# A change to a kernel

A Trainium2 kernel in Tile. Each change is traced through the code before it is run; then its result is given, and at the end why.

## The inputs

The reference program's inputs, by name, type and shape:

~~~text
x: float32 [8, 256, 1024]
ctx_4096: float32 [8, 256, 1024]
L0_attn_w_qkv: float32 [1024, 1536]
L0_attn_w_o: float32 [1024, 1024]
L0_xattn_Wq: float32 [1024, 1024]
L0_xattn_bq: float32 [1024]
L0_xattn_Wk: float32 [1024, 1024]
L0_xattn_bk: float32 [1024]
L0_ffn_qweight: int32 [8, 1024, 32]
L0_ffn_lut4: float32 [1024, 16]
L0_ffn_lut8: float32 [1024, 256]
L0_ffn_bias: float32 [1024]
~~~

## The kernel

This version passes the check below.

~~~python
from contextlib import ExitStack
import concourse.bass as bass
import concourse.tile as tile
from concourse import mybir
from concourse.bass import ts
from concourse.masks import make_identity
from concourse._compat import with_exitstack
F32 = mybir.dt.float32
BF16 = mybir.dt.bfloat16
I32 = mybir.dt.int32
AF = mybir.ActivationFunctionType
ALU = mybir.AluOpType
AX = mybir.AxisListType
PSUM = bass.MemoryType.PSUM
P = 128
B, S, D = 8, 256, 1024
NT = B * S // P
KC = D // P
NST = S // P
HD = 32
NKV = 8
EPS = 1e-5
EST_T = 64.0
NEG = -3.0e38
ROPE_THETA = 10000.0
def run(steps):
    for _ in steps:
        pass
@with_exitstack
def decoder_layer(
    ctx: ExitStack,
    tc: tile.TileContext,
    x: bass.AP,
    x_t: bass.AP,
    c: bass.AP,
    c_t: bass.AP,
    w_q: bass.AP,
    w_kv: bass.AP,
    w_o: bass.AP,
    wq: bass.AP,
    wk: bass.AP,
    wk_t: bass.AP,
    bq: bass.AP,
    bk: bass.AP,
    qweight: bass.AP,
    lut4: bass.AP,
    lut8: bass.AP,
    f_bias: bass.AP,
    rope: bass.AP,
    bit: bass.AP,
    out: bass.AP,
):
    nc = tc.nc
    const = ctx.enter_context(tc.tile_pool(name="const", bufs=1))
    small = ctx.enter_context(tc.tile_pool(name="small", bufs=4))
    dram = ctx.enter_context(tc.tile_pool(name="dram", bufs=1, space=bass.MemoryType.DRAM))
    p_tp = ctx.enter_context(tc.tile_pool(name="p_tp", bufs=2, space=PSUM))
    def bank(pool, tag, bufs=None):
        return pool.tile([P, 512], F32, tag=tag, name=tag, bufs=bufs)
    ident = const.tile([P, P], F32, name="ident")
    make_identity(nc, ident)
    eps = const.tile([P, 1], F32, name="eps")
    nc.vector.memset(eps, EPS)
    ones = const.tile([P, 1], F32, name="ones")
    nc.vector.memset(ones, 1.0)
    causal = const.tile([P, S], F32, name="causal")
    nc.gpsimd.memset(causal, 0.0)
    nc.gpsimd.affine_select(
        out=causal,
        in_=causal,
        compare_op=ALU.is_ge,
        fill=NEG,
        base=P,
        pattern=[[-1, S]],
        channel_multiplier=1,
    )
    bqk = const.tile([P, 1], F32, name="bqk")
    wkq = const.tile([P, KC], F32, name="wkq")
    norms = const.tile([P, NT], F32, name="norms")
    m_d = dram.tile([KC, P, D + 2], F32, name="m_d")
    wr_d = dram.tile([KC, P, D], F32, name="wr_d")
    wf_d = dram.tile([2, 2, P, 4, 512], F32, name="wf_d")
    u_d = dram.tile([D], F32, name="u_d")
    q_d = [dram.tile([2, P, 4, S], F32, name=f"q_d{b}") for b in range(B)]
    k_d = [dram.tile([P, 2, S], F32, name=f"k_d{b}") for b in range(B)]
    v_d = [dram.tile([P, NST, NKV * HD], F32, name=f"v_d{b}") for b in range(B)]
    h1_d = [dram.tile([P, D], F32, name=f"h1_d{t}") for t in range(NT)]
    h2_d = [dram.tile([P, D], F32, name=f"h2_d{t}") for t in range(NT)]
    def left_side(eng, a11, a12, a21, a22, s1, s2, s3, s4):
        eng.tensor_tensor(s1, a21, a22, ALU.add)
        eng.tensor_tensor(s2, s1, a11, ALU.subtract)
        eng.tensor_tensor(s3, a11, a21, ALU.subtract)
        eng.tensor_tensor(s4, a12, s2, ALU.subtract)
        return [None, a11, a12, s4, a22, s1, s2, s3]
    def right_side(eng, b11, b12, b21, b22, t1, t2, t3, t4):
        eng.tensor_tensor(t1, b12, b11, ALU.subtract)
        eng.tensor_tensor(t2, b22, t1, ALU.subtract)
        eng.tensor_tensor(t3, b22, b12, ALU.subtract)
        eng.tensor_tensor(t4, b21, t2, ALU.subtract)
        return [None, b11, b21, b22, t4, t1, t2, t3]
    def winograd(pool, product, put, add, xbufs=None):
        xb = bank(pool, "x", xbufs)
        product(1, xb, True)
        put(0, 0, xb)
        yield
        zb = bank(pool, "z")
        product(2, zb, True)
        add(0, 0, zb)
        yield
        product(6, xb, False)
        put(0, 1, xb)
        yield
        zb = bank(pool, "z")
        product(5, zb, True)
        put(1, 1, zb)
        yield
        product(7, xb, False)
        add(1, 1, xb)
        yield
        product(3, zb, False)
        add(0, 1, zb)
        yield
        product(4, xb, False)
        put(1, 0, xb)
        yield
    def token_rows(a, w, n=512):
        def product(i, ps, start):
            for k in range(4):
                nc.tensor.matmul(
                    ps[:, :n],
                    lhsT=a[i][:, k, :],
                    rhs=w[i][:, k, :],
                    start=start and k == 0,
                    stop=k == 3,
                    skip_group_check=not start,
                )
        return product
    def weight_rows(w, t):
        def product(i, ps, start):
            for d in range(4):
                for k in range(4):
                    nc.tensor.matmul(
                        ps[:, ts(d, P)],
                        lhsT=w[i][:, k, ts(d, P)],
                        rhs=t[i][:, k, :],
                        start=start and d == 0 and k == 0,
                        stop=k == 3,
                        skip_group_check=True,
                    )
        return product
    def quads(pool, src, tag, width=512):
        t = [pool.tile([P, 4, width], F32, name=f"{tag}{i}", tag=f"{tag}{i}") for i in range(7)]
        for i in (0, 2, 1, 3):
            nc.sync.dma_start(t[i], src[i // 2, i % 2])
        return t
    def right_quads(eng, pool, src, tag, width=512):
        b11, b12, b21, b22, t1, t2, t4 = quads(pool, src, tag, width)
        return right_side(eng, b11, b12, b21, b22, t1, t2, b12, t4)
    def token_sides(side, pool, tag, t):
        s = pool.tile([P, 3, 4, P], F32, tag=tag, name=tag, bufs=1)
        low, high = slice(0, 4), slice(4, 8)
        sums = (s[:, 0], s[:, 1], t[:, 1, low], s[:, 2])
        if side is left_side:
            return side(nc.gpsimd, t[:, 0, low], t[:, 0, high], t[:, 1, low], t[:, 1, high], *sums)
        return side(nc.gpsimd, t[:, 0, low], t[:, 1, low], t[:, 0, high], t[:, 1, high], *sums)
    def transpose_rows(dst, srcs):
        for i, half in ((i, half) for i in range(len(srcs)) for half in range(2)):
            ps = bank(p_tp, "tp")
            for q in range(4):
                nc.tensor.transpose(ps[:, ts(q, P)], srcs[i][:, ts(4 * half + q, P)], ident)
            to = dst[:, i, 4 * half : 4 * half + 4, :].rearrange("p k s -> p (k s)")
            if half:
                nc.vector.tensor_copy(to, ps)
            else:
                nc.scalar.copy(to, ps)
    def layernorm(tiles):
        n = len(tiles)
        mv = small.tile([P, n, 2], F32, tag="mv", name="mv")
        for i, t in enumerate(tiles):
            st = small.tile([P, 2, 6], F32, tag="st", name="st")
            for half in range(2):
                nc.vector.bn_stats(st[:, half, :], t[:, ts(half, 512)])
            nc.vector.bn_aggr(mv[:, i, :], st.rearrange("p a b -> p (a b)"))
        sd = small.tile([P, n], F32, tag="sd", name="sd")
        nc.scalar.activation(sd, mv[:, :, 1], AF.Sqrt, bias=eps)
        rs = small.tile([P, n], F32, tag="rs", name="rs")
        nc.vector.reciprocal(rs, sd)
        for i, t in enumerate(tiles):
            nc.vector.tensor_scalar(
                t, t, mv[:, i, 0:1], rs[:, i : i + 1], op0=ALU.subtract, op1=ALU.mult
            )
    def dequant(pool, bits, planes, lut, width, bufs):
        leaves = 1 << (planes - 1)
        words = width // 32
        for oi in range(KC):
            qw = pool.tile([P, planes, D // 32], I32, tag="qw", name="qw", bufs=bufs)
            nc.sync.dma_start(qw, qweight[:planes, ts(oi, P), :].rearrange("b o w -> o b w"))
            lt = pool.tile([P, leaves, 2], F32, tag="lt", name="lt", bufs=bufs)
            nc.sync.dma_start(lt, lut[ts(oi, P), :].rearrange("o (k two) -> o k two", two=2))
            for i in range(0, D, width):
                m = pool.tile([P, planes, words, 32], I32, tag="m", name="m")
                nc.vector.tensor_tensor(
                    m,
                    qw[:, :, i // 32 : i // 32 + words, None].to_broadcast([P, planes, words, 32]),
                    bits[:, None, None, :].to_broadcast([P, planes, words, 32]),
                    ALU.bitwise_and,
                )
                m3 = m.rearrange("p b w s -> p b (w s)")
                t = pool.tile([P, leaves, width], F32, tag="t", name="t", bufs=bufs)
                nc.scalar.copy(t, lt[:, :, 0:1].to_broadcast([P, leaves, width]))
                nc.vector.copy_predicated(
                    t,
                    m3[:, 0:1, :].to_broadcast([P, leaves, width]),
                    lt[:, :, 1:2].to_broadcast([P, leaves, width]),
                )
                for lev in range(1, planes):
                    step = 1 << lev
                    n = leaves // step
                    nc.vector.copy_predicated(
                        t[:, 0::step, :],
                        m3[:, lev : lev + 1, :].to_broadcast([P, n, width]),
                        t[:, step // 2 :: step, :],
                    )
                nc.sync.dma_start(wr_d[oi, :, i : i + width], t[:, 0, :])
                yield
    def transpose_weights(pool, oi, put):
        row = pool.tile([P, D], F32, tag="row", name="row")
        nc.sync.dma_start(row, wr_d[oi])
        for half in range(2):
            tp = bank(p_tp, "tp")
            for q in range(4):
                nc.tensor.transpose(tp[:, ts(q, P)], row[:, ts(4 * half + q, P)], ident)
            put(tp, half)
    m_stack = ExitStack()
    m_pool = m_stack.enter_context(tc.tile_pool(name="m", bufs=1))
    third = (D + 2) // 3
    def weight_product():
        bq_bc = m_pool.tile([P, D], F32, name="bq_bc")
        nc.sync.dma_start(bq_bc, bq.partition_broadcast(P))
        wide = m_pool.tile([P, D], F32, tag="wide", name="wide")
        nc.sync.dma_start(wide, bk.partition_broadcast(P))
        nc.vector.tensor_tensor_reduce(
            wide, wide, bq_bc, 1.0, 0.0, op0=ALU.mult, op1=ALU.add, accum_out=bqk
        )
        for n in range(3):
            wk_n = m_pool.tile([P, KC, third], F32, tag="wk", name="wk", bufs=2)
            nc.sync.dma_start(wk_n, wk[n])
            for i in range(KC):
                wq_i = m_pool.tile([P, KC, P], F32, tag="wq", name="wq", bufs=2)
                nc.sync.dma_start(wq_i, wq[i])
                yield
                ps = bank(p2, "z")[:, :third]
                for k in range(KC):
                    nc.tensor.matmul(
                        ps,
                        lhsT=wq_i[:, k, :],
                        rhs=wk_n[:, k, :],
                        start=(k == 0),
                        stop=(k == KC - 1),
                    )
                m = m_pool.tile([P, third], F32, tag="m", name="m", bufs=2)
                nc.scalar.copy(m, ps)
                nc.sync.dma_start(m_d[i, :, ts(n, third)], m)
                if n == 2:
                    u = D - 2 * third
                    nc.sync.dma_start(u_d[ts(i, P)].rearrange("(p o) -> p o", o=1), m[:, u : u + 1])
                    wide = m_pool.tile([P, D], F32, tag="wide", name="wide")
                    nc.sync.dma_start(wide, wk_t[ts(i, P), :])
                    nc.vector.tensor_tensor_reduce(
                        wide, wide, bq_bc, 1.0, 0.0, op0=ALU.mult, op1=ALU.add,
                        accum_out=wkq[:, i : i + 1],
                    )
    dq = m_stack.enter_context(tc.tile_pool(name="dq", bufs=1))
    bits = dq.tile([P, 32], I32, name="bits")
    low = dequant(dq, bits, 4, lut4, 128, 2)
    def low_steps(n):
        for _ in range(n):
            next(low, None)
    def low_transposes(oi):
        def put(tp, half):
            stage = dq.tile([P, 4, P], F32, tag="stage", name="stage")
            nc.scalar.copy(stage.rearrange("p q o -> p (q o)"), tp)
            nc.sync.dma_start(wf_d[half, oi // 4, :, :, ts(oi % 4, P)], stage)
        transpose_weights(dq, oi, put)
    s1_stack = ExitStack()
    p1 = s1_stack.enter_context(tc.tile_pool(name="p1", bufs=2, space=PSUM))
    w_pool = s1_stack.enter_context(tc.tile_pool(name="wa", bufs=1, side="right"))
    f_pool = s1_stack.enter_context(tc.tile_pool(name="f", bufs=2, side="right"))
    def tokens_of(b):
        xt = f_pool.tile([P, NST, KC, P], F32, tag="xt", name="xt")
        for st, half in ((0, 0), (0, 1), (1, 1), (1, 0)):
            low_high = slice(4 * half, 4 * half + 4)
            nc.sync.dma_start(xt[:, st, low_high], x_t[b, :, st, low_high])
            if b == 0 and st == 0:
                nc.sync.dma_start(raw_q[2 * half], w_q[half, 0])
        return xt
    raw_q = [w_pool.tile([P, 4, 512], F32, name=f"wq{i}") for i in range(7)]
    xt_0 = tokens_of(0)
    nc.sync.dma_start(raw_q[1], w_q[0, 1])
    nc.sync.dma_start(raw_q[3], w_q[1, 1])
    b11, b12, b21, b22, t1, t2, t4 = raw_q
    w1q = right_side(nc.vector, b11, b12, b21, b22, t1, t2, b12, t4)
    w1kv = right_quads(nc.vector, w_pool, w_kv, "wkv", NKV * HD)
    nc.sync.dma_start(bits, bit)
    cs = f_pool.tile([P, NST, 48], F32, name="cs", bufs=1)
    nc.sync.dma_start(cs, rope.rearrange("(s p) a -> p s a", p=P))
    def rotate(acc, st, jn, to):
        n = HD * 4 * jn
        pairs = acc[:, :n].rearrange("p (r j i two) -> p r j i two", r=4, j=jn, two=2)
        order = "p (j r i two) -> p r j i two" if jn == 4 else "p (r j i two) -> p r j i two"
        ra = f_pool.tile([P, 512], F32, tag="ra", name="ra")
        rb = f_pool.tile([P, 512], F32, tag="rb", name="rb")
        pa, pb = (t[:, :n].rearrange(order, r=4, j=jn, two=2) for t in (ra, rb))
        cos, nsin, sin = (
            cs[:, st : st + 1, None, ts(i, 16)].to_broadcast([P, 4, jn, 16]) for i in range(3)
        )
        nc.vector.tensor_tensor(pa[..., 0], pairs[..., 0], cos, ALU.mult)
        nc.vector.tensor_tensor(pa[..., 1], pairs[..., 1], cos, ALU.mult)
        nc.vector.tensor_tensor(pb[..., 0], pairs[..., 1], nsin, ALU.mult)
        nc.vector.tensor_tensor(pb[..., 1], pairs[..., 0], sin, ALU.mult)
        nc.gpsimd.tensor_tensor(ra[:, :n], ra[:, :n], rb[:, :n], ALU.add)
        def turn():
            tp = bank(p_tp, "tp")
            for j in range(jn):
                nc.tensor.transpose(tp[:, ts(j, P)], ra[:, ts(j, P)], ident)
            tp = tp[:, :n].rearrange("p (j s) -> p j s", j=jn)
            nc.scalar.mul(to, tp, 1.0 / HD**0.5 if jn == 4 else 1.0)
        later.append(turn)
    later = []
    def front(b):
        xt = tokens_of(b) if b else xt_0
        a = token_sides(left_side, f_pool, "sx", xt)
        k_t = f_pool.tile([P, 2, S], F32, tag="k_t", name="k_t", bufs=1)
        v = f_pool.tile([P, NST, NKV * HD], F32, tag="v", name="v", bufs=1)
        q_t = [f_pool.tile([P, 4, S], F32, tag=f"q_t{jb}", name="q_t", bufs=1) for jb in range(2)]
        acc = {}
        def put_q(st, half, ps):
            acc[st, half] = f_pool.tile([P, 512], F32, tag="acc", name="acc", bufs=4)
            nc.scalar.copy(acc[st, half], ps)
            if (st, half) == (1, 0):
                finish_q(st, half)
        def add_q(st, half, ps):
            nc.vector.tensor_tensor(acc[st, half], ps, acc[st, half], ALU.add)
            finish_q(st, half)
        def finish_q(st, half):
            rotate(acc[st, half], st, 4, q_t[half][:, :, ts(st, P)])
        def put_kv(st, half, ps):
            n = NKV * HD
            if half:
                nc.scalar.copy(v[:, st, :], ps[:, :n])
                return
            acc[st] = f_pool.tile([P, 512], F32, tag="acc", name="acc", bufs=4)
            nc.scalar.copy(acc[st][:, :n], ps[:, :n])
            if st == 1:
                rotate(acc[st], st, 2, k_t[:, :, ts(st, P)])
        def add_kv(st, half, ps):
            n = NKV * HD
            to = v[:, st, :] if half else acc[st][:, :n]
            nc.vector.tensor_tensor(to, ps[:, :n], to, ALU.add)
            if not half:
                rotate(acc[st], st, 2, k_t[:, :, ts(st, P)])
        yield from winograd(p1, token_rows(a, w1q), put_q, add_q)
        def keep_q():
            for jb in range(2):
                nc.sync.dma_start(q_d[b][jb], q_t[jb])
        later.append(keep_q)
        yield from winograd(p1, token_rows(a, w1kv, NKV * HD), put_kv, add_kv)
        def keep_kv():
            nc.sync.dma_start(k_d[b], k_t)
            nc.sync.dma_start(v_d[b], v)
        later.append(keep_kv)
    n = 0
    due = []
    for b in range(B):
        for _ in front(b):
            for f in due:
                f()
            due, later[:] = later[:], []
            n += 1
            if n % 3 == 0:
                low_steps(1)
    for f in due + later:
        f()
    s1_stack.close()
    w_pool = ctx.enter_context(tc.tile_pool(name="w", bufs=1, side="right"))
    o_stack = ExitStack()
    p2 = o_stack.enter_context(tc.tile_pool(name="p2", bufs=1, space=PSUM))
    o_pool = o_stack.enter_context(tc.tile_pool(name="o", bufs=2, side="right"))
    a_stack = ExitStack()
    a_pool = a_stack.enter_context(tc.tile_pool(name="a", bufs=2, side="right"))
    fetched = {}
    def fetch_qkv(b):
        k_t = a_pool.tile([P, 2, S], F32, tag="k_t", name="k_t")
        nc.sync.dma_start(k_t, k_d[b])
        q_t = []
        for jb in range(2):
            t = a_pool.tile([P, 4, S], F32, tag="q_t", name="q_t", bufs=3)
            nc.sync.dma_start(t, q_d[b][jb])
            q_t.append(t)
        v = a_pool.tile([P, NST, NKV * HD], F32, tag="v", name="v")
        nc.sync.dma_start(v, v_d[b])
        fetched[b] = q_t, k_t, v
    fetch_qkv(0)
    w2 = right_quads(nc.gpsimd, w_pool, w_o, "w")
    o_ts = {}
    class Visit:
        def __init__(self, b, jb, st, j0, nj):
            self.b, self.jb, self.st, self.j0, self.nj = b, jb, st, j0, nj
            self.nk = P * (st + 1)
        def scores(self):
            q_t, k_t, self.v = fetched[self.b]
            self.ps = [p2.tile([P, 2, 512], F32, tag=f"sc{i}", name="sc") for i in range(2)]
            for j in range(self.nj):
                for r in range(4):
                    rows = slice(HD * r, HD * r + HD)
                    nc.tensor.matmul(
                        self.ps[r // 2][:, r % 2, j * self.nk : (j + 1) * self.nk],
                        lhsT=q_t[self.jb][rows, self.j0 + j, ts(self.st, P)],
                        rhs=k_t[rows, self.jb, : self.nk],
                        start=True,
                        stop=True,
                    )
        def softmax(self):
            n, nk = 2 * self.nj, self.nk
            self.pr = []
            for half in range(2):
                pr = a_pool.tile([P, n, nk], F32, tag="pr", name="pr", bufs=4)
                nc.vector.tensor_tensor(
                    pr,
                    self.ps[half].rearrange("p r (j t) -> p (r j) t", t=nk),
                    causal[:, None, S - nk :].to_broadcast([P, n, nk]),
                    ALU.add,
                )
                nm = small.tile([P, n], F32, tag="nm", name="nm")
                nc.vector.tensor_reduce(nm, pr, AX.X, ALU.max, negate=True)
                sums = small.tile([P, n], F32, tag="sums", name="sums")
                for i in range(n):
                    nc.scalar.activation(
                        pr[:, i, :],
                        pr[:, i, :],
                        AF.Exp,
                        bias=nm[:, i : i + 1],
                        accum_out=sums[:, i : i + 1],
                    )
                rsum = small.tile([P, n], F32, tag="rsum", name="rsum")
                nc.vector.reciprocal(rsum, sums)
                nc.gpsimd.tensor_tensor(
                    pr, pr, rsum[:, :, None].to_broadcast([P, n, nk]), ALU.mult
                )
                self.pr.append(pr)
        def turn(self, half):
            st, nj = self.st, self.nj
            if half == 0:
                self.pt = a_pool.tile([P, st + 1, 4, nj, P], F32, tag="pt", name="pt")
            blocks = self.pr[half].rearrange("p n (k s) -> p (n k) s", s=P)
            for i in range(2):
                tp = bank(p_tp, "tp")
                for q in range(4):
                    nc.tensor.transpose(tp[:, ts(q, P)], blocks[:, 4 * i + q, :], ident)
                to = self.pt[:, :, 2 * half + i, :, :]
                src = tp.rearrange("p (j k s) -> p k j s", j=nj, k=st + 1)
                if st:
                    nc.scalar.copy(to, src)
                else:
                    nc.vector.tensor_copy(to, src)
        def values(self):
            b, st, nj = self.b, self.st, self.nj
            pv = bank(p_tp, "tp")[:, : nj * P]
            for kt in range(st + 1):
                for r in range(4):
                    nc.tensor.matmul(
                        pv[HD * r : HD * r + HD, :],
                        lhsT=self.v[:, kt, ts(4 * self.jb + r, HD)],
                        rhs=self.pt[:, kt, r, :, :],
                        start=(kt == 0),
                        stop=(kt == st),
                        tile_position=(0, HD * r),
                    )
            j = 4 * self.jb + self.j0
            nc.scalar.copy(o_ts[b][:, st, j : j + nj, :].rearrange("p k s -> p (k s)"), pv)
    def project(b):
        a = token_sides(left_side, o_pool, "so", o_ts.pop(b))
        tiles = []
        for st in range(NST):
            t = o_pool.tile([P, D], F32, tag="h", name="h", bufs=4)
            nc.sync.dma_start(t, x[ts(NST * b + st, P), :])
            tiles.append(t)
        def add(st, half, ps):
            to = tiles[st][:, ts(half, 512)]
            nc.vector.tensor_tensor(to, ps, to, ALU.add)
        yield from winograd(p2, token_rows(a, w2), add, add)
        layernorm(tiles)
        for st in range(NST):
            nc.sync.dma_start(h1_d[NST * b + st], tiles[st])
        yield
    product = weight_product()
    def products(n):
        for _ in range(n):
            next(product, None)
            yield
    def weights_turned(n):
        for _ in range(n):
            low_transposes(turned[0])
            turned[0] += 1
            yield
    turned = [0]
    mw = []
    def cross_weights():
        m_stack.close()
        pool = ctx.enter_context(tc.tile_pool(name="mq", bufs=1))
        quad = {}
        for kh, dh in ((0, 0), (0, 1), (1, 1), (1, 0)):
            quad[dh, kh] = t = pool.tile([P, 4, 512], F32, name=f"m{dh}{kh}")
            nc.sync.dma_start(
                t, m_d[4 * kh : 4 * kh + 4, :, ts(dh, 512)].rearrange("k p c -> p k c")
            )
        sums = [pool.tile([P, 4, 512], F32, name=f"ms{i}") for i in range(3)]
        a21 = quad[1, 0]
        mw.extend(
            left_side(
                nc.gpsimd, quad[0, 0], quad[0, 1], a21, quad[1, 1], sums[0], sums[1], a21, sums[2]
            )
        )
    ROUNDS = [(jb, *r) for jb in range(2) for r in ((0, 0, 4), (1, 0, 2), (1, 2, 2))]
    visits = [Visit(b, *r) for b in range(B) for r in ROUNDS]
    EACH = len(ROUNDS)
    LAG = 2
    todo = iter(())
    left, portions = 0, 1
    def fill():
        nonlocal left, portions
        n = -(-left // portions)
        for _ in range(n):
            next(todo, None)
        left, portions = left - n, portions - 1
    def chain(*its):
        for it in its:
            yield from it
    todo, left, portions = products(12), 12, 2 * (EACH + LAG)
    for k in range(len(visits) + LAG):
        b = k // EACH
        if k < len(visits):
            if k % EACH == 0:
                o_ts[b] = o_pool.tile([P, NST, KC, P], F32, tag="o_t", name="o_t")
            visits[k].scores()
        if k >= LAG:
            visits[k - LAG].values()
        if k >= EACH and k % EACH == LAG:
            run(todo)
            parts, left = [project(b - 1)], 8
            if b <= 4:
                parts.append(products(3 if b < 4 else 4))
                left += 3 if b < 4 else 4
            if 3 <= b <= 5:
                parts.append(weights_turned(3 if b < 5 else 2))
                left += 3 if b < 5 else 2
            todo, portions = chain(*parts), 2 * EACH
            if b == 3:
                assert next(low, None) is None
            if b == 6:
                cross_weights()
        if k < len(visits):
            visits[k].softmax()
            if k % EACH == 1 and b + 1 < B:
                fetch_qkv(b + 1)
        fill()
        if k % 2 == 0:
            low_steps(3)
        if 1 <= k <= len(visits):
            visits[k - 1].turn(0)
        fill()
        if 1 <= k <= len(visits):
            visits[k - 1].turn(1)
    run(todo)
    a_stack.close()
    s3_stack = ExitStack()
    c1_pool = s3_stack.enter_context(tc.tile_pool(name="c1", bufs=1))
    u_bc = c1_pool.tile([P, D], F32, name="u_bc")
    nc.sync.dma_start(u_bc, u_d.partition_broadcast(P))
    h = {}
    q2s = {}
    softs = {}
    def fetch_h(b):
        h[b] = []
        for st in range(NST):
            t = c1_pool.tile([P, D], F32, tag="h", name="h", bufs=6)
            nc.sync.dma_start(t, h1_d[NST * b + st])
            h[b].append(t)
    def q_project(b):
        h_t = c1_pool.tile([P, NST, KC, P], F32, tag="h_t", name="h_t")
        transpose_rows(h_t, h[b])
        t = token_sides(right_side, c1_pool, "th", h_t)
        q2 = c1_pool.tile([P, KC, S], F32, tag="q2", name="q2")
        q2s[b] = q2
        def put(dh, st, ps):
            to = q2[:, 4 * dh : 4 * dh + 4, ts(st, P)]
            bias = wkq[:, 4 * dh : 4 * dh + 4, None].to_broadcast([P, 4, P])
            nc.vector.tensor_tensor(to, ps.rearrange("p (d s) -> p d s", d=4), bias, ALU.add)
        def add(dh, st, ps):
            to = q2[:, 4 * dh : 4 * dh + 4, ts(st, P)]
            nc.vector.tensor_tensor(to, ps.rearrange("p (d s) -> p d s", d=4), to, ALU.add)
        return winograd(p3, weight_rows(mw, t), put, add, 2)
    def score(b):
        ct_b = c_pool.tile([P, KC, S], F32, tag="ct_b", name="ct_b")
        nc.sync.dma_start(ct_b, c_t[b])
        scale = 1.0 / D**0.5
        q2 = q2s.pop(b)
        softs[b] = []
        for st in range(NST):
            ps = bank(p3, "sc", 1)
            for d in range(KC):
                nc.tensor.matmul(
                    ps[:, :S],
                    lhsT=q2[:, d, ts(st, P)],
                    rhs=ct_b[:, d, :],
                    start=(d == 0),
                    stop=(d == KC - 1),
                )
            uh = c_pool.tile([P, D], BF16, tag="junk", name="uh")
            own = small.tile([P, 1], F32, tag="own", name="own")
            nc.vector.tensor_tensor_reduce(
                uh, h[b][st], u_bc, 1.0, bqk, op0=ALU.mult, op1=ALU.add, accum_out=own
            )
            nm = small.tile([P, 1], F32, tag="nm2", name="nm2")
            nc.vector.tensor_reduce(nm, ps[:, :S], AX.X, ALU.max)
            nc.vector.tensor_tensor(nm, nm, own, ALU.add)
            nc.vector.tensor_tensor(nm, own, nm, ALU.subtract)
            nc.vector.tensor_scalar(nm, nm, scale, None, ALU.mult)
            pr = c_pool.tile([P, S], F32, tag="pr2", name="pr2", bufs=2)
            sm = small.tile([P, 1], F32, tag="sm2", name="sm2")
            nc.scalar.activation(pr, ps[:, :S], AF.Exp, bias=nm, scale=scale, accum_out=sm)
            rsum = small.tile([P, 1], F32, tag="rs2", name="rs2")
            nc.vector.reciprocal(rsum, sm)
            softs[b].append((pr, rsum))
    def values(b):
        c_b = c_pool.tile([P, NST, D], F32, tag="c_b", name="c_b")
        nc.sync.dma_start(c_b, c[b].rearrange("(c p) d -> p c d", p=P))
        tiles = h[b]
        for st, (pr, rsum) in enumerate(softs.pop(b)):
            tp = bank(p_tp, "tp")
            for q in range(NST):
                nc.tensor.transpose(tp[:, ts(q, P)], pr[:, ts(q, P)], ident)
            pt = c_pool.tile([P, S], F32, tag="pt2", name="pt2", bufs=2)
            nc.scalar.copy(pt, tp[:, :S])
            for half in range(2):
                ps = bank(p3, "pv", 2)
                for q in range(NST):
                    nc.tensor.matmul(
                        ps,
                        lhsT=pt[:, ts(q, P)],
                        rhs=c_b[:, q, ts(half, 512)],
                        start=(q == 0),
                        stop=(q == NST - 1),
                    )
                to = tiles[st][:, ts(half, 512)]
                nc.vector.scalar_tensor_tensor(to, ps, rsum, to, op0=ALU.mult, op1=ALU.add)
        layernorm(tiles)
        for st in range(NST):
            nc.sync.dma_start(h2_d[NST * b + st], tiles[st])
    def feed_forward(b):
        tiles = h.pop(b)
        h_t = c_pool.tile([P, NST, KC, P], F32, tag="h_t2", name="h_t2")
        transpose_rows(h_t, tiles)
        a = token_sides(left_side, c_pool, "sf", h_t)
        for st, t in enumerate(tiles):
            sq = c_pool.tile([P, D], BF16, tag="junk", name="sq")
            i = NST * b + st
            nc.scalar.activation(sq, t, AF.Square, accum_out=norms[:, i : i + 1])
            nc.gpsimd.tensor_tensor(t, t, bias_bc, ALU.add)
        def add(st, half, ps):
            to = tiles[st][:, ts(half, 512)]
            nc.vector.tensor_tensor(to, ps, to, ALU.add)
        yield from winograd(p3, token_rows(a, wf), add, add, 2)
        layernorm(tiles)
        for st in range(NST):
            nc.sync.dma_start(out[ts(NST * b + st, P), :], tiles[st])
    fetch_h(0)
    run(project(B - 1))
    o_stack.close()
    p3 = s3_stack.enter_context(tc.tile_pool(name="p3", bufs=1, space=PSUM))
    c_pool = s3_stack.enter_context(tc.tile_pool(name="c", bufs=1, side="right"))
    bias_bc = c_pool.tile([P, D], F32, name="bias_bc")
    nc.sync.dma_start(bias_bc, f_bias.partition_broadcast(P))
    for i in range(B + 1):
        if i + 1 < B:
            fetch_h(i + 1)
        for n, _ in enumerate(q_project(i) if i < B else range(4)):
            if n == 3 and i > 0:
                values(i - 1)
        if i == 0:
            wf = right_quads(nc.gpsimd, w_pool, wf_d, "w")
        if i < B:
            score(i)
        if i > 0:
            run(feed_forward(i - 1))
    s3_stack.close()
    late = ctx.enter_context(tc.tile_pool(name="late", bufs=1))
    p4 = ctx.enter_context(tc.tile_pool(name="p4", bufs=2, space=PSUM))
    high = late.tile([P, NT], I32, name="high")
    nc.vector.tensor_scalar(high, norms, EST_T * EST_T, None, ALU.is_gt)
    most = late.tile([P, 1], F32, name="most")
    nc.vector.tensor_reduce(most, high, AX.X, ALU.max)
    ps = bank(p4, "mm")
    nc.tensor.matmul(ps[:1, :1], lhsT=most, rhs=ones, start=True, stop=True)
    count = late.tile([1, 1], I32, name="count")
    nc.vector.tensor_copy(count, ps[:1, :1])
    found = nc.values_load(count[:1, :1], min_val=0, max_val=P)
    with tc.If(found > 0):
        with tc.tile_pool(name="d", bufs=1, side="right") as d_pool:
            bits_h = d_pool.tile([P, 32], I32, name="bits_h")
            nc.sync.dma_start(bits_h, bit)
            bias_h = d_pool.tile([P, D], F32, name="bias_h")
            nc.sync.dma_start(bias_h, f_bias.partition_broadcast(P))
            wh = [d_pool.tile([P, D], F32, name=f"wh{k}") for k in range(KC)]
            def put(tp, half):
                for q in range(4):
                    nc.scalar.copy(wh[4 * half + q][:, ts(oi, P)], tp[:, ts(q, P)])
            run(dequant(d_pool, bits_h, 8, lut8, 64, 1))
            for oi in range(KC):
                transpose_weights(d_pool, oi, put)
            for t in range(NT):
                hh = d_pool.tile([P, D], F32, tag="hh", name="hh")
                nc.sync.dma_start(hh, h2_d[t])
                h_t = d_pool.tile([P, 1, KC, P], F32, tag="h_t", name="h_t")
                transpose_rows(h_t, [hh])
                nc.vector.tensor_tensor(hh, hh, bias_h, ALU.add)
                for half in range(2):
                    ps = bank(p4, "mm")
                    for k in range(KC):
                        nc.tensor.matmul(
                            ps,
                            lhsT=h_t[:, 0, k, :],
                            rhs=wh[k][:, ts(half, 512)],
                            start=(k == 0),
                            stop=(k == KC - 1),
                        )
                    to = hh[:, ts(half, 512)]
                    nc.vector.tensor_tensor(to, ps, to, ALU.add)
                layernorm([hh])
                y = d_pool.tile([P, D], F32, tag="y", name="y")
                nc.sync.dma_start(y, out[ts(t, P), :])
                nc.vector.copy_predicated(y, high[:, t : t + 1].to_broadcast([P, D]), hh)
                nc.sync.dma_start(out[ts(t, P), :], y)
def _rope_table(np):
    inv_freq = (1.0 / ROPE_THETA ** (np.arange(0, HD, 2, dtype=np.float32) / np.float32(HD))).astype(
        np.float32
    )
    angles = np.arange(S, dtype=np.float32)[:, None] * inv_freq[None, :]
    cos, sin = np.cos(angles), np.sin(angles)
    return np.concatenate([cos, -sin, sin], axis=1).astype(np.float32)
def kernel(**inputs):
    import numpy as np
    import concourse.bacc as bacc
    from concourse.bass_utils import run_bass_kernel_spmd
    given = {k: np.asarray(v) for k, v in inputs.items()}
    x, c = given["x"], given["ctx_4096"]
    bit = np.left_shift(np.uint32(1), np.arange(32, dtype=np.uint32)).view(np.int32)
    w_qkv = given["L0_attn_w_qkv"]
    w_o = given["L0_attn_w_o"].reshape(2, 4, 4, HD, D).transpose(0, 2, 1, 3, 4).reshape(D, D)
    wk = given["L0_xattn_Wk"]
    wk_bk = np.concatenate([wk, given["L0_xattn_bk"][:, None], np.zeros((D, 1), np.float32)], axis=1)
    def blocks(w):
        return w.reshape(2, 4, P, 2, -1).transpose(0, 3, 2, 1, 4)
    def pieces(w, n, width):
        return w.reshape(KC, P, n, width).transpose(2, 1, 0, 3)
    arrays = {
        "x": x.reshape(B * S, D),
        "x_t": x.reshape(B, NST, P, KC, P).transpose(0, 4, 1, 3, 2),
        "c": c,
        "c_t": c.reshape(B, S, KC, P).transpose(0, 3, 2, 1),
        "w_q": blocks(w_qkv[:, :D]),
        "w_kv": blocks(w_qkv[:, D:]),
        "w_o": blocks(w_o),
        "wq": pieces(given["L0_xattn_Wq"], KC, P),
        "wk": pieces(wk_bk, 3, (D + 2) // 3),
        "wk_t": wk.T,
        "bq": given["L0_xattn_bq"],
        "bk": given["L0_xattn_bk"],
        "qweight": given["L0_ffn_qweight"],
        "lut4": given["L0_ffn_lut4"],
        "lut8": given["L0_ffn_lut8"],
        "f_bias": given["L0_ffn_bias"],
        "rope": _rope_table(np),
        "bit": np.tile(bit, (P, 1)),
    }
    arrays = {f"in_{k}": np.ascontiguousarray(v) for k, v in arrays.items()}
    nc = bacc.Bacc("TRN2", target_bir_lowering=False, num_devices=1)
    args = [
        nc.dram_tensor(k, v.shape, mybir.dt.from_np(v.dtype), kind="ExternalInput").ap()
        for k, v in arrays.items()
    ]
    out = nc.dram_tensor("out", (B * S, D), F32, kind="ExternalOutput").ap()
    with tile.TileContext(nc, schedule_with_timeline_sim=True) as tc:
        decoder_layer(tc, *args, out)
    r = run_bass_kernel_spmd(nc, [arrays], core_ids=[0])
    return r.results[0]["out"].reshape(B, S, D)
~~~

## The check

Each version is built for the chip and then run in the instruction-level simulator with its race detector on. The run must end, and the outputs must be finite and agree with the reference within bounds. A version can fail by a data race, a semaphore race, a deadlock, NaN or inf, wrong values, a read of memory that it has not written, or a refusal by the build. The simulator fills memory that was never written with NaN and refuses most reads of bytes that still belong to an earlier tile. Tile gives a tile its slot at its first write; tiles of one tag take their slots in the order in which the code first writes them, while other ready work may be reordered; a deadlock over slots is found when the kernel is built. The race detector takes semaphore waits and drains, with what follows from them, as order. Queue order serves between TensorE's matmuls and transposes, except in the row-tile case below; on another engine it does not order a compute instruction's write after an earlier compute instruction's read, whatever the distance. It also counts as data races, when nothing orders them, two engines on one PSUM bank and 32-partition quadrant, reads included; two matmuls from different row tiles of one tiling mode into one bank and quadrant; and two Pool instructions in which different Q7 cores both read or both write the same 16 partitions, the cores being counted from each operand's start partition. A wait on an engine's compute instruction covers its earlier compute instructions. Most reads of SBUF or PSUM bytes last written under another tensor's name are refused, padding included.

## Change 1, to the kernel above

~~~diff
--- before.py
+++ after.py
@@ -55,6 +55,10 @@
     small = ctx.enter_context(tc.tile_pool(name="small", bufs=4))
     dram = ctx.enter_context(tc.tile_pool(name="dram", bufs=1, space=bass.MemoryType.DRAM))
     p_tp = ctx.enter_context(tc.tile_pool(name="p_tp", bufs=2, space=PSUM))
+    def matmul(*args, **kw):
+        tc.keep_in_program_order(nc.tensor.matmul(*args, **kw))
+    def transpose(*args):
+        tc.keep_in_program_order(nc.tensor.transpose(*args))
     def bank(pool, tag, bufs=None):
         return pool.tile([P, 512], F32, tag=tag, name=tag, bufs=bufs)
     ident = const.tile([P, P], F32, name="ident")
@@ -126,7 +130,7 @@
     def token_rows(a, w, n=512):
         def product(i, ps, start):
             for k in range(4):
-                nc.tensor.matmul(
+                matmul(
                     ps[:, :n],
                     lhsT=a[i][:, k, :],
                     rhs=w[i][:, k, :],
@@ -139,7 +143,7 @@
         def product(i, ps, start):
             for d in range(4):
                 for k in range(4):
-                    nc.tensor.matmul(
+                    matmul(
                         ps[:, ts(d, P)],
                         lhsT=w[i][:, k, ts(d, P)],
                         rhs=t[i][:, k, :],
@@ -167,7 +171,7 @@
         for i, half in ((i, half) for i in range(len(srcs)) for half in range(2)):
             ps = bank(p_tp, "tp")
             for q in range(4):
-                nc.tensor.transpose(ps[:, ts(q, P)], srcs[i][:, ts(4 * half + q, P)], ident)
+                transpose(ps[:, ts(q, P)], srcs[i][:, ts(4 * half + q, P)], ident)
             to = dst[:, i, 4 * half : 4 * half + 4, :].rearrange("p k s -> p (k s)")
             if half:
                 nc.vector.tensor_copy(to, ps)
@@ -229,7 +233,7 @@
         for half in range(2):
             tp = bank(p_tp, "tp")
             for q in range(4):
-                nc.tensor.transpose(tp[:, ts(q, P)], row[:, ts(4 * half + q, P)], ident)
+                transpose(tp[:, ts(q, P)], row[:, ts(4 * half + q, P)], ident)
             put(tp, half)
     m_stack = ExitStack()
     m_pool = m_stack.enter_context(tc.tile_pool(name="m", bufs=1))
@@ -251,7 +255,7 @@
                 yield
                 ps = bank(p2, "z")[:, :third]
                 for k in range(KC):
-                    nc.tensor.matmul(
+                    matmul(
                         ps,
                         lhsT=wq_i[:, k, :],
                         rhs=wk_n[:, k, :],
@@ -270,6 +274,7 @@
                         wide, wide, bq_bc, 1.0, 0.0, op0=ALU.mult, op1=ALU.add,
                         accum_out=wkq[:, i : i + 1],
                     )
+    product = weight_product()
     dq = m_stack.enter_context(tc.tile_pool(name="dq", bufs=1))
     bits = dq.tile([P, 32], I32, name="bits")
     low = dequant(dq, bits, 4, lut4, 128, 2)
@@ -308,7 +313,7 @@
         n = HD * 4 * jn
         pairs = acc[:, :n].rearrange("p (r j i two) -> p r j i two", r=4, j=jn, two=2)
         order = "p (j r i two) -> p r j i two" if jn == 4 else "p (r j i two) -> p r j i two"
-        ra = f_pool.tile([P, 512], F32, tag="ra", name="ra")
+        ra = f_pool.tile([P, 512], F32, tag="ra", name="ra", bufs=4)
         rb = f_pool.tile([P, 512], F32, tag="rb", name="rb")
         pa, pb = (t[:, :n].rearrange(order, r=4, j=jn, two=2) for t in (ra, rb))
         cos, nsin, sin = (
@@ -322,10 +327,10 @@
         def turn():
             tp = bank(p_tp, "tp")
             for j in range(jn):
-                nc.tensor.transpose(tp[:, ts(j, P)], ra[:, ts(j, P)], ident)
+                transpose(tp[:, ts(j, P)], ra[:, ts(j, P)], ident)
             tp = tp[:, :n].rearrange("p (j s) -> p j s", j=jn)
             nc.scalar.mul(to, tp, 1.0 / HD**0.5 if jn == 4 else 1.0)
-        later.append(turn)
+        later.append((step + 3, turn))
     later = []
     def front(b):
         xt = tokens_of(b) if b else xt_0
@@ -363,23 +368,23 @@
         def keep_q():
             for jb in range(2):
                 nc.sync.dma_start(q_d[b][jb], q_t[jb])
-        later.append(keep_q)
+        later.append((step + 3, keep_q))
         yield from winograd(p1, token_rows(a, w1kv, NKV * HD), put_kv, add_kv)
         def keep_kv():
             nc.sync.dma_start(k_d[b], k_t)
             nc.sync.dma_start(v_d[b], v)
-        later.append(keep_kv)
-    n = 0
-    due = []
+        later.append((step + 3, keep_kv))
+    step = 0
     for b in range(B):
         for _ in front(b):
-            for f in due:
-                f()
-            due, later[:] = later[:], []
-            n += 1
-            if n % 3 == 0:
+            step += 1
+            while later and later[0][0] <= step:
+                later.pop(0)[1]()
+            if step % 4 == 0:
                 low_steps(1)
-    for f in due + later:
+            if step == 80:
+                next(product)
+    for _, f in later:
         f()
     s1_stack.close()
     w_pool = ctx.enter_context(tc.tile_pool(name="w", bufs=1, side="right"))
@@ -409,12 +414,12 @@
             self.nk = P * (st + 1)
         def scores(self):
             q_t, k_t, self.v = fetched[self.b]
-            self.ps = [p2.tile([P, 2, 512], F32, tag=f"sc{i}", name="sc") for i in range(2)]
+            self.ps = p2.tile([P, 4, 512], F32, tag="sc", name="sc")
             for j in range(self.nj):
                 for r in range(4):
                     rows = slice(HD * r, HD * r + HD)
-                    nc.tensor.matmul(
-                        self.ps[r // 2][:, r % 2, j * self.nk : (j + 1) * self.nk],
+                    matmul(
+                        self.ps[:, r, j * self.nk : (j + 1) * self.nk],
                         lhsT=q_t[self.jb][rows, self.j0 + j, ts(self.st, P)],
                         rhs=k_t[rows, self.jb, : self.nk],
                         start=True,
@@ -427,7 +432,7 @@
                 pr = a_pool.tile([P, n, nk], F32, tag="pr", name="pr", bufs=4)
                 nc.vector.tensor_tensor(
                     pr,
-                    self.ps[half].rearrange("p r (j t) -> p (r j) t", t=nk),
+                    self.ps[:, 2 * half : 2 * half + 2, :].rearrange("p r (j t) -> p (r j) t", t=nk),
                     causal[:, None, S - nk :].to_broadcast([P, n, nk]),
                     ALU.add,
                 )
@@ -456,7 +461,7 @@
             for i in range(2):
                 tp = bank(p_tp, "tp")
                 for q in range(4):
-                    nc.tensor.transpose(tp[:, ts(q, P)], blocks[:, 4 * i + q, :], ident)
+                    transpose(tp[:, ts(q, P)], blocks[:, 4 * i + q, :], ident)
                 to = self.pt[:, :, 2 * half + i, :, :]
                 src = tp.rearrange("p (j k s) -> p k j s", j=nj, k=st + 1)
                 if st:
@@ -468,7 +473,7 @@
             pv = bank(p_tp, "tp")[:, : nj * P]
             for kt in range(st + 1):
                 for r in range(4):
-                    nc.tensor.matmul(
+                    matmul(
                         pv[HD * r : HD * r + HD, :],
                         lhsT=self.v[:, kt, ts(4 * self.jb + r, HD)],
                         rhs=self.pt[:, kt, r, :, :],
@@ -493,7 +498,6 @@
         for st in range(NST):
             nc.sync.dma_start(h1_d[NST * b + st], tiles[st])
         yield
-    product = weight_product()
     def products(n):
         for _ in range(n):
             next(product, None)
@@ -536,7 +540,8 @@
     def chain(*its):
         for it in its:
             yield from it
-    todo, left, portions = products(12), 12, 2 * (EACH + LAG)
+    run(products(2))
+    todo, left, portions = products(10), 10, 2 * (EACH + LAG)
     for k in range(len(visits) + LAG):
         b = k // EACH
         if k < len(visits):
@@ -549,8 +554,8 @@
             run(todo)
             parts, left = [project(b - 1)], 8
             if b <= 4:
-                parts.append(products(3 if b < 4 else 4))
-                left += 3 if b < 4 else 4
+                parts.append(products(3))
+                left += 3
             if 3 <= b <= 5:
                 parts.append(weights_turned(3 if b < 5 else 2))
                 left += 3 if b < 5 else 2
@@ -578,6 +583,7 @@
     u_bc = c1_pool.tile([P, D], F32, name="u_bc")
     nc.sync.dma_start(u_bc, u_d.partition_broadcast(P))
     h = {}
+    qs = {}
     q2s = {}
     softs = {}
     def fetch_h(b):
@@ -586,10 +592,11 @@
             t = c1_pool.tile([P, D], F32, tag="h", name="h", bufs=6)
             nc.sync.dma_start(t, h1_d[NST * b + st])
             h[b].append(t)
-    def q_project(b):
+    def q_begin(b):
         h_t = c1_pool.tile([P, NST, KC, P], F32, tag="h_t", name="h_t")
         transpose_rows(h_t, h[b])
-        t = token_sides(right_side, c1_pool, "th", h_t)
+        qs[b] = token_sides(right_side, c1_pool, "th", h_t)
+    def q_project(b):
         q2 = c1_pool.tile([P, KC, S], F32, tag="q2", name="q2")
         q2s[b] = q2
         def put(dh, st, ps):
@@ -599,7 +606,7 @@
         def add(dh, st, ps):
             to = q2[:, 4 * dh : 4 * dh + 4, ts(st, P)]
             nc.vector.tensor_tensor(to, ps.rearrange("p (d s) -> p d s", d=4), to, ALU.add)
-        return winograd(p3, weight_rows(mw, t), put, add, 2)
+        return winograd(p3, weight_rows(mw, qs.pop(b)), put, add, 2)
     def score(b):
         ct_b = c_pool.tile([P, KC, S], F32, tag="ct_b", name="ct_b")
         nc.sync.dma_start(ct_b, c_t[b])
@@ -609,7 +616,7 @@
         for st in range(NST):
             ps = bank(p3, "sc", 1)
             for d in range(KC):
-                nc.tensor.matmul(
+                matmul(
                     ps[:, :S],
                     lhsT=q2[:, d, ts(st, P)],
                     rhs=ct_b[:, d, :],
@@ -632,20 +639,25 @@
             rsum = small.tile([P, 1], F32, tag="rs2", name="rs2")
             nc.vector.reciprocal(rsum, sm)
             softs[b].append((pr, rsum))
+    def turn(b):
+        turned = []
+        for pr, rsum in softs[b]:
+            tp = bank(p_tp, "tp")
+            for q in range(NST):
+                transpose(tp[:, ts(q, P)], pr[:, ts(q, P)], ident)
+            pt = c_pool.tile([P, S], F32, tag="pt2", name="pt2", bufs=2)
+            nc.scalar.copy(pt, tp[:, :S])
+            turned.append((pt, rsum))
+        softs[b] = turned
     def values(b):
         c_b = c_pool.tile([P, NST, D], F32, tag="c_b", name="c_b")
         nc.sync.dma_start(c_b, c[b].rearrange("(c p) d -> p c d", p=P))
         tiles = h[b]
-        for st, (pr, rsum) in enumerate(softs.pop(b)):
-            tp = bank(p_tp, "tp")
-            for q in range(NST):
-                nc.tensor.transpose(tp[:, ts(q, P)], pr[:, ts(q, P)], ident)
-            pt = c_pool.tile([P, S], F32, tag="pt2", name="pt2", bufs=2)
-            nc.scalar.copy(pt, tp[:, :S])
+        for st, (pt, rsum) in enumerate(softs.pop(b)):
             for half in range(2):
                 ps = bank(p3, "pv", 2)
                 for q in range(NST):
-                    nc.tensor.matmul(
+                    matmul(
                         ps,
                         lhsT=pt[:, ts(q, P)],
                         rhs=c_b[:, q, ts(half, 512)],
@@ -654,45 +666,59 @@
                     )
                 to = tiles[st][:, ts(half, 512)]
                 nc.vector.scalar_tensor_tensor(to, ps, rsum, to, op0=ALU.mult, op1=ALU.add)
-        layernorm(tiles)
-        for st in range(NST):
+            layernorm(tiles[st : st + 1])
             nc.sync.dma_start(h2_d[NST * b + st], tiles[st])
-    def feed_forward(b):
-        tiles = h.pop(b)
+    fs = {}
+    def f_begin(b):
         h_t = c_pool.tile([P, NST, KC, P], F32, tag="h_t2", name="h_t2")
-        transpose_rows(h_t, tiles)
-        a = token_sides(left_side, c_pool, "sf", h_t)
-        for st, t in enumerate(tiles):
+        transpose_rows(h_t, h[b])
+        fs[b] = token_sides(left_side, c_pool, "sf", h_t)
+        for st, t in enumerate(h[b]):
             sq = c_pool.tile([P, D], BF16, tag="junk", name="sq")
             i = NST * b + st
             nc.scalar.activation(sq, t, AF.Square, accum_out=norms[:, i : i + 1])
             nc.gpsimd.tensor_tensor(t, t, bias_bc, ALU.add)
+    def feed_forward(b):
+        tiles = h.pop(b)
         def add(st, half, ps):
             to = tiles[st][:, ts(half, 512)]
             nc.vector.tensor_tensor(to, ps, to, ALU.add)
-        yield from winograd(p3, token_rows(a, wf), add, add, 2)
-        layernorm(tiles)
-        for st in range(NST):
-            nc.sync.dma_start(out[ts(NST * b + st, P), :], tiles[st])
+            if (st, half) in ((0, 1), (1, 0)):
+                parts[st] += 1
+                if parts[st] == 2 - st:
+                    layernorm(tiles[st : st + 1])
+                    nc.sync.dma_start(out[ts(NST * b + st, P), :], tiles[st])
+        parts = [0, 0]
+        return winograd(p3, token_rows(fs.pop(b), wf), add, add, 2)
+    def beside(steps, **at):
+        for n, _ in enumerate(steps, 1):
+            if f"s{n}" in at:
+                at[f"s{n}"]()
     fetch_h(0)
-    run(project(B - 1))
+    beside(project(B - 1), s4=lambda: q_begin(0))
     o_stack.close()
     p3 = s3_stack.enter_context(tc.tile_pool(name="p3", bufs=1, space=PSUM))
     c_pool = s3_stack.enter_context(tc.tile_pool(name="c", bufs=1, side="right"))
     bias_bc = c_pool.tile([P, D], F32, name="bias_bc")
     nc.sync.dma_start(bias_bc, f_bias.partition_broadcast(P))
-    for i in range(B + 1):
+    for i in range(B):
         if i + 1 < B:
             fetch_h(i + 1)
-        for n, _ in enumerate(q_project(i) if i < B else range(4)):
-            if n == 3 and i > 0:
-                values(i - 1)
         if i == 0:
+            run(q_project(0))
             wf = right_quads(nc.gpsimd, w_pool, wf_d, "w")
-        if i < B:
-            score(i)
-        if i > 0:
-            run(feed_forward(i - 1))
+            score(0)
+            q_begin(1)
+            continue
+        beside(q_project(i), s3=lambda: turn(i - 1), s4=lambda: values(i - 1))
+        f_begin(i - 1)
+        score(i)
+        if i + 1 < B:
+            beside(feed_forward(i - 1), s4=lambda: q_begin(i + 1))
+        else:
+            beside(feed_forward(i - 1), s3=lambda: turn(i), s4=lambda: values(i))
+    f_begin(B - 1)
+    run(feed_forward(B - 1))
     s3_stack.close()
     late = ctx.enter_context(tc.tile_pool(name="late", bufs=1))
     p4 = ctx.enter_context(tc.tile_pool(name="p4", bufs=2, space=PSUM))
@@ -701,7 +727,7 @@
     most = late.tile([P, 1], F32, name="most")
     nc.vector.tensor_reduce(most, high, AX.X, ALU.max)
     ps = bank(p4, "mm")
-    nc.tensor.matmul(ps[:1, :1], lhsT=most, rhs=ones, start=True, stop=True)
+    matmul(ps[:1, :1], lhsT=most, rhs=ones, start=True, stop=True)
     count = late.tile([1, 1], I32, name="count")
     nc.vector.tensor_copy(count, ps[:1, :1])
     found = nc.values_load(count[:1, :1], min_val=0, max_val=P)
@@ -727,7 +753,7 @@
                 for half in range(2):
                     ps = bank(p4, "mm")
                     for k in range(KC):
-                        nc.tensor.matmul(
+                        matmul(
                             ps,
                             lhsT=h_t[:, 0, k, :],
                             rhs=wh[k][:, ts(half, 512)],
~~~

### Trace

1. Hunks in order.
- `matmul` and `transpose` wrap the TensorE calls and hand each result to `tc.keep_in_program_order`; the call sites are swapped throughout.
- `product = weight_product()` moves up.
- `ra` goes from 2 to 4 slots.
- `later` holds `(step + 3, f)`. `low_steps(1)` runs every 4 steps, and `next(product)` runs at step 80.
- `sc0`/`sc1` become one `sc` tile of 4 banks.
- `products(12)` splits into 2 + 10, and the batch-4 portion drops from 4 to 3.
- `q_begin`, `turn(b)` and `f_begin` are cut out of `q_project`, `values` and `feed_forward`. Layernorm runs per tile there.
- `beside` drives the last loop, whose range is now `B`.

2. Fixed TensorE order can deadlock if a tile's first write waits for a slot that only a later TensorE instruction frees. So each tag must have its (i-n)th tile finished, in code order, before tile i is first written. Does `ra` meet this? With `step` equal to s-1 while step s runs, a turn is due at s+2. Per batch of 14 steps the rotates fall at 2, 5, 6, 7, 9 and 14, and the turns at 4, 7, 8, 9, 11 and 16. At rotate 7 the unturned ones are 5, 6 and 7, which is three against `bufs=4`. The turn for 14 comes at next-batch step 2, before rotate 5. This holds for first, middle and last batches. After batch 7, `for _, f in later` flushes the rest.

3. Do `keep_q` and `keep_kv` still follow the writes they copy? The q rotate of step 7 is entered as 6+3=9. `keep_q` is appended on resuming after the seventh yield, when `step` is 7, so it is due at 10. The kv rotate at 14 is due at 16 and `keep_kv` at 17. The list is non-decreasing, so popping its head is correct. The next `q_t` write is at 18, the next `k_t` write at 25 and the next `v` write at 24; each comes after its copy in code order.

4. Space for `ra`: it adds 4096 bytes in stage 1. const is about 1728 and small about 1536. m is 8192+21888+8192+2752=41024, and dq is 17664. wa is 57344+28672=86016. f is 16384+384+8192+4096+6144+2048+2048+8192+8192=55680. The sum is 203648 against about 208 KiB. It fits with about 9 KiB over.

5. Does `next(product)` at step 80 touch `p2` before it exists? There are 112 steps, so step 80 is reached. The generator loads `bq_bc`, `wide`, `wk_n` and `wq_i`, then stops at `yield`, ahead of `bank(p2, "z")`. `run(products(2))` comes after `p2` is opened. Calls total 1+2+10+3·4=25, meaning 24 yields plus the resume that finishes tile 24. The batch-4 portion drains at `run(todo)` for b=5, before `cross_weights()` closes `m_stack` at b=6.

6. Slower `low`: are all weights dequantized before they are turned? The generator has 8·8=64 steps. Stage 1 gives 112/4=28. Even k from 0 to 18 gives 10·3=30, so 58 are done at k=20, where `assert next(low, None) is None` runs. Does it fire? The generator uses a bare `yield`, so `next` returns None in any case; the assert passes and makes it 59. `low_steps(3)` at k=20 gives 62, and k=22 completes 64. `weights_turned` at b=3 reads `wr_d` rows 0 to 2, needing 24 steps. Rows 3 to 5 are queued at k=26, and rows 6 and 7 at k=32. All of them are written earlier in code, so the shortfall does no harm.

7. `sc`: p2 holds x 1, z 1 and sc 4, plus `p_tp` 2, which is 8 banks. Row tile r writes `self.ps[:, r, ...]`, bank r only, so two row tiles never meet in a bank; the Trainium skill's PSUM page makes that pairing a collision. Columns `nj * nk` are 4·128 or 2·256, both 512, so softmax reads only written columns. `scores(k)` needs the slot from visit k-1, whose `softmax()` is traced in the preceding iteration. No cycle and no unwritten read.

8. Attention under fixed order: `fetch_qkv(b+1)` at k%6=1 loads a second `q_t` into 3 slots. That load waits for batch b's first `q_t`, last used by scores at k%6=2, which is later code. Does TensorE need that load first? Those scores use batch b's own tiles and `sc`, freed by the current softmax. The load is a DMA, not a kept instruction, and ready DMAs may pass it. First use is in batch b+1, so no cycle. `pt` with 2 slots: `values(k-2)` precedes the `turn` that writes visit k-1's tile.

9. Last loop: `h` has 6 slots. `fetch_h(i+1)` takes batch i-2's slots, whose `feed_forward` ran in iteration i-1. `q_begin(i+1)` rewrites `h_t` and `th` after `q_project(i)`; at i=0 it follows `run(q_project(0))`. It reads `h[i+1]`, fetched at the top. `q_begin(0)` within `project(B - 1)` uses `c1_pool` and `p_tp`, both open, and `fetch_h(0)` precedes it.

10. `softs`: `score(0)`, then at i=1 `turn(0)` and `values(0)`, then `score(1)`. So `pr2` and `pt2`, 2 slots each, are emptied before refilling. At i=7 the else branch runs `turn(7)` and `values(7)`, after `score(7)`. `q2` of batch i is read by `score(i)` before `q_project(i+1)` writes. PSUM in p3: x 2, z 1, sc 1 and pv 2, plus tp 2, is 8. `values` takes `pv` while `x` is open, a different bank, so no accumulation bits are shared.

11. `feed_forward.add` order is (0,0), (0,0), (0,1), (1,1), (1,1), (0,1), (1,0). `parts[0]` reaches 2 at the second (0,1), when row tile 0 is complete. `parts[1]` reaches 1 at (1,0), the last add. Layernorm therefore sees full rows. `f_begin(i-1)` transposes and squares after `values(i-1)` normalized, and the bias add follows in code. `h_t2` is rewritten only after the previous `feed_forward`. All 16 `norms` columns are written, `f_begin(B - 1)` supplying the last two.

12. Pool operands in `token_sides` and the bias add start at partition 0 in SBUF, so Q7 cores keep their own partitions. The body of `keep_in_program_order`, also applied inside `tc.If`, is not printed; nothing visible turns it into a fault.

13. Weighing: the riskiest new access is the turning of `wr_d` rows with dequantization behind its old pace. It is closed by `low_steps(3)` at k=20 and 22, before rows 3 to 7 are turned. The fixed TensorE order agrees with slot order at every tag checked. The forecast is a pass, with residual doubt over the unseen ordering call.

Verdict before the run: it passes the check (chance of passing: 82 in 100).

### Result

The version passed the check.

## Why change 1 passed

A near version deadlocked:

~~~text
DeadlockException: Deadlock detected!
Tile wq_1923 (needed by I-1924, InstDMACopy from kernel.py::250) is waiting for a slot of tag 'wq' (without tag= or offset=, a tile's tag is its name) of pool 'm' (bufs=2); all of that tag's slots are held by wq_1188, wq_1909.
Tile wk_3838 (needed by I-3839, InstDMACopy from kernel.py::247) is waiting for a slot of tag 'wk' (without tag= or offset=, a tile's tag is its name) of pool 'm' (bufs=2); all of that tag's slots are held by wk_1186, wk_2233.
[cut]
~~~

From that version to this one:

~~~diff
--- before.py
+++ after.py
@@ -64,4 +64,6 @@
     ident = const.tile([P, P], F32, name="ident")
     make_identity(nc, ident)
+    eps = const.tile([P, 1], F32, name="eps")
+    nc.vector.memset(eps, EPS)
     ones = const.tile([P, 1], F32, name="ones")
     nc.vector.memset(ones, 1.0)
@@ -184,6 +186,8 @@
                 nc.vector.bn_stats(st[:, half, :], t[:, ts(half, 512)])
             nc.vector.bn_aggr(mv[:, i, :], st.rearrange("p a b -> p (a b)"))
+        sd = small.tile([P, n], F32, tag="sd", name="sd")
+        nc.scalar.activation(sd, mv[:, :, 1], AF.Sqrt, bias=eps)
         rs = small.tile([P, n], F32, tag="rs", name="rs")
-        nc.vector.tensor_scalar(rs, mv[:, :, 1], EPS, -0.5, op0=ALU.add, op1=ALU.pow)
+        nc.vector.reciprocal(rs, sd)
         for i, t in enumerate(tiles):
             nc.vector.tensor_scalar(
@@ -327,5 +331,5 @@
             tp = tp[:, :n].rearrange("p (j s) -> p j s", j=jn)
             nc.scalar.mul(to, tp, 1.0 / HD**0.5 if jn == 4 else 1.0)
-        later.append((n + 3, turn))
+        later.append((step + 3, turn))
     later = []
     def front(b):
@@ -365,19 +369,19 @@
             for jb in range(2):
                 nc.sync.dma_start(q_d[b][jb], q_t[jb])
-        later.append((n + 3, keep_q))
+        later.append((step + 3, keep_q))
         yield from winograd(p1, token_rows(a, w1kv, NKV * HD), put_kv, add_kv)
         def keep_kv():
             nc.sync.dma_start(k_d[b], k_t)
             nc.sync.dma_start(v_d[b], v)
-        later.append((n + 3, keep_kv))
-    n = 0
+        later.append((step + 3, keep_kv))
+    step = 0
     for b in range(B):
         for _ in front(b):
-            n += 1
-            while later and later[0][0] <= n:
+            step += 1
+            while later and later[0][0] <= step:
                 later.pop(0)[1]()
-            if n % 4 == 0:
+            if step % 4 == 0:
                 low_steps(1)
-            if n == 80:
+            if step == 80:
                 next(product)
     for _, f in later:
~~~

The schedule of `later` could most easily have broken. TensorE calls now keep program order, so a `turn` that frees a slot must stand in code before any kept TensorE call that waits, directly or through the accumulators and PSUM banks, for a fifth `ra` tile. `later.append((step + 3, turn))` reads the enclosing counter, and `rotate` assigns no `step`. Turns come two steps after their rotates, so at most three `ra` tiles are held of `bufs=4`.

The near version wrote `later.append((n + 3, turn))`. Inside `rotate`, `n = HD * 4 * jn` is local: 512 or 256, giving due steps 515 or 259. Stage 1 ends at step 112, and `while later and later[0][0] <= n` tests only the head, so the first 515 also blocks `keep_q` and `keep_kv`. All turns land after the last stage-1 matmul. Rotates 2, 5, 6 and 7 fill `ra`; the one at 9 waits. The accumulators and PSUM banks then back up, and the kept matmuls stand ahead of the freeing transposes.

The message prints only `wq` and `wk`, and part is cut. Those loads are likely downstream: their slots wait on product matmuls behind the stall. The rule, first-write slots plus kept order, comes from the stated builder rules and code. The eps and Sqrt hunks alone were not run.

On a chip. No chip run of this version is shown, and a pass in the simulator leaves that open.

The trace in hindsight. Steps 2 and 3 decide it: due steps 4, 7, 8, 9, 11, 16, with `keep_q` at 10 and `keep_kv` at 17, recount correctly, as does the limit of three held `ra` tiles. Recounting confirms 203648 bytes, 25 product calls, 58 dequantization steps before the k=20 assert and 8 PSUM banks in both phases. Step 2's "must" is too strong: step 8's second `q_t` load stands in code before the scores that free its slot, and the version passed. Step 2 used `step` without asking which scope `rotate` reads, the very point on which the near version fell. Step 13 put the main risk in `wr_d`; the near run shows a deadlock over slots. Step 12 rested on the unprinted body of `keep_in_program_order`; the pass settles that doubt for this build and simulator run.

To carry over. When deferred work gets a due step from a closure counter and TensorE order is fixed, check which scope each function reads that name from, then count the slots held until the work falls due.
